# A change to a kernel

A Trainium2 kernel in raw Bass. Each change is traced through the code before it is run; then its result is given, and at the end why.

## The inputs

From the reference program:

~~~python
kernel_name = 'mk_conv_seq_d2_conv_nhwc128_r2_6e53fd'
~~~

The reference program's inputs, by name, type and shape:

~~~text
x: float32 [1, 256, 256, 64]
L0_conv_mask: float32 [1, 256, 256]
L0_conv_ln_w: float32 [64]
L0_conv_ln_b: float32 [64]
L0_conv_W_ap: float32 [64, 64]
L0_conv_b_ap: float32 [64]
L0_conv_W_ag: float32 [64, 64]
L0_conv_b_ag: float32 [64]
L0_conv_W_bp: float32 [64, 64]
L0_conv_b_bp: float32 [64]
L0_conv_W_bg: float32 [64, 64]
L0_conv_b_bg: float32 [64]
L0_conv_W_z: float32 [64, 64]
L0_conv_b_z: float32 [64]
L1_conv_ln1_w: float32 [64]
L1_conv_ln1_b: float32 [64]
L1_conv_left1: float32 [64, 64]
L1_conv_left2: float32 [64, 64]
L1_conv_right1: float32 [64, 64]
L1_conv_right2: float32 [64, 64]
L1_conv_ln2_w: float32 [64]
L1_conv_ln2_b: float32 [64]
L1_conv_out_w: float32 [64, 64]
L1_conv_gate: float32 [64, 64]
~~~

## The kernel

This version passes the check below. Parts that the changes do not touch are left out, as marked.

~~~python
from contextlib import ExitStack
import concourse.bass as bass
from concourse import mybir
F32 = mybir.dt.float32
BF16 = mybir.dt.bfloat16
ALU = mybir.AluOpType
ACT = mybir.ActivationFunctionType
P = 128
C = 64
N = 256
HALVES = N // P
EPS = 1e-5
ROOT_C = C ** 0.5
# ... lines 14 to 36 left out
def chunk_of(k):
# ... lines 38 to 41 left out
    elif k < 6 * CHUNKS:
# ... lines 43 to 51 left out
for _k in range(DIRECT, K_END):
    if _k < 4 * CHUNKS:
        LOAD_OF[_k] = _k
    elif _k < 6 * CHUNKS:
# ... lines 56 to 70 left out
P_LAGS = dict(stats=0, root=0, centre=0, norm=1, turn=1, turn_out=2, mix=2, spread=-1,
              gate=1, gate_out=3, scale=3, load=3, residual=4, store=5, gate_load=-3, project=0, gates=1, make=1)
LATE_Z_LAGS = dict(Z_LAGS, turn_x=4, xt=5, col=5, store=6)
LAGS = {
# ... lines 75 to 84 left out
    "p alone": dict(P_LAGS, centre=1, norm=2, turn=2, turn_out=3, mix=3, spread=0, gate=2, gate_out=3, scale=4,
                    load=3, residual=4, store=5),
}
def schedule():
# ... lines 89 to 102 left out
                {2: (0, 0, 1), 4: (0, 1, 0), 6: (0, 0, 2), 8: (0, 1, 1), 10: (0, 0, 3), 12: (0, 1, 2), 15: (0, 1, 3)})
    for n in range(STEPS):
        tick("x with chunks", X_BASE + n, [64 + 2 * n, 65 + 2 * n])
    contraction(1)
    for n in range(STEPS):
        tick("x with chunks", X_BASE + STEPS + n, [96 + 2 * n, 97 + 2 * n])
    contraction(2)
    for n in range(STEPS):
        tick("x in contraction", X_BASE + 2 * STEPS + n, unit=(3, n))
    for n in range(2 * STEPS):
        tick("x every other tick", X_BASE + 3 * STEPS + n // 2 if n % 2 == 0 else None,
             [128 + 2 * n, 129 + 2 * n], spill=(1, 0, (n - 20) // 3) if n in (20, 23, 26, 29) else None)
    contraction(4, {}, {2 * n: (1, 1, n) for n in range(4)})
    for n in range(STEPS):
        tick("p with chunks", P_BASE + n, [192 + 2 * n, 193 + 2 * n])
    contraction(5)
    for n in range(STEPS):
        tick("p with chunks", P_BASE + STEPS + n, [224 + 2 * n, 225 + 2 * n])
    contraction(6)
    for n in range(STEPS):
        tick("p in contraction", P_BASE + 2 * STEPS + n, unit=(7, n))
    tick("end")
    for n in range(STEPS):
        tick("p alone", P_BASE + 3 * STEPS + n)
    for _ in range(9):
        tick("end")
# ... lines 129 to 134 stand in the diff
    steps, halves, of_half = {}, {}, {}
    for t, (phase, m, hs, _, _) in enumerate(TICKS):
        for stage, lag in LAGS.get(phase, {}).items():
            if stage in ("project", "gates", "make"):
                for h in hs:
                    halves.setdefault((stage, t + lag), []).append(h)
                    of_half[(stage, h)] = t + lag
            elif m is not None:
                steps.setdefault((stage, t + lag), []).append(m)
                of_half[(stage, "step", m)] = t + lag
    return steps, halves, of_half
DUE_STEPS, DUE_HALVES, TICK_OF = due_stages()
for _q in range(3):
    _ahead = next(t for t, tick in enumerate(TICKS) if tick[3] == (_q, UNITS - 4))
    for _m in range(X_BASE + _q * STEPS, X_BASE + _q * STEPS + RING):
        DUE_STEPS[("load", TICK_OF[("load", "step", _m)])].remove(_m)
        DUE_STEPS.setdefault(("load", _ahead + (_q == 0)), []).append(_m)
def due(stage, t, kinds="zxp"):
    return [m for m in DUE_STEPS.get((stage, t), []) if step(m)[0] in kinds]
def due_halves(stage, t):
    return DUE_HALVES.get((stage, t), [])
def unit_at(t):
    return TICKS[t][3] if 0 <= t < T_END else None
POOL_MASKS = 3 * C // 4
MASK_FIRST = 22
# ... lines 160 to 186 left out
    groups, before = 0, {}
# ... lines 188 to 211 left out
def triangle_layers(nc, x, mask, ln_w, ln_b, W_ap, b_ap, W_ag, b_ag, W_bp, b_bp, W_bg, b_bg,
# ... lines 213 to 219 left out
    with ExitStack() as ctx:
        def sb(name, shape, dt=F32):
            return ctx.enter_context(nc.sbuf_tensor(name, shape, dt))
        def sem(name):
            return ctx.enter_context(nc.semaphore(name))
# ... lines 225 to 255 left out
        var = sb("var", [P, 2, COLS])
        ident = sb("ident", [P, P])
        ident_b = sb("ident_b", [P, P], BF16)
        ones_b = sb("ones_b", [P, P], BF16)
        w_both = sb("w_both", [P, 2, 2, 2 * C], BF16)
        w_lhs = [sb("w_lhs0", [P, 2, 2 * C], BF16), w_both[:, :, 0]]
        w_rhs = [sb("w_rhs0", [P, 2, 2 * C], BF16), w_both[:, :, 1]]
        w_gate = sb("w_gate", [P, 2, C], BF16)
        w_out = [sb(f"w_out{n}", [P, P]) for n in range(2)]
        w_pairs = sb("w_pairs", [P, P])
        bz_rows = sb("bz_rows", [P, C], BF16)
        ln2 = sb("ln2", [P, 2])
        c_eps = sb("c_eps", [P, COLS])
        minus_half = sb("minus_half", [P, COLS])
        banks = [ctx.enter_context(nc.psum_tensor(f"bank{n}", [P, 2, 512], F32)) for n in range(2)]
        ps_t = ctx.enter_context(nc.psum_tensor("ps_t", [P, COLS // 2, P], F32))
        ps_w = ctx.enter_context(nc.psum_tensor("ps_w", [P, COLS, C], F32))
        newton_p = ps_w[:, 0:2, :].rearrange("p a c -> p (a c)")[:, 0:8 * COLS].rearrange(
            "p (n s t) -> p n s t", n=4, s=2)
        newton_b = banks[0][:, 0, 0:8 * COLS].rearrange("p (n s t) -> p n s t", n=4, s=2)
        ps_x = ctx.enter_context(nc.psum_tensor("ps_x", [P, 2, COLS, P], BF16))
        ps_g = [ps_x[:, n].bitcast(F32).rearrange("p t c -> p (t c)").rearrange(
            "p (t c) -> p t c", c=C) for n in range(2)]
        first_loaded, loaded = sem("first_loaded"), sem("loaded")
# ... lines 280 to 285 stand in the diff
        chunk_landed = [sem(f"chunk_landed{n}") for n in range(CHUNK_RING)]
        gchunk_landed = [sem(f"gchunk_landed{n}") for n in range(2)]
        gate_spread = sem("gate_spread")
        xt_stored = [sem(f"xt_stored{n}") for n in range(2)]
        col_done = sem("col_done")
        col_stored = [sem(f"col_stored{n}") for n in range(4)]
        spilled = [[sem(f"spilled{n}{kh}") for kh in range(HALVES)] for n in range(2)]
        restored = [sem(f"restored{n}") for n in range(GROUPS_C)]
        stats_done, var_done, rooted = sem("stats_done"), sem("var_done"), sem("rooted")
        newton, rooted_z = sem("newton"), sem("rooted_z")
        centred_v, centred_p = sem("centred_v"), sem("centred_p")
        normed, high_done = sem("normed"), sem("high_done")
        low_v, low_p = sem("low_v"), sem("low_p")
        x_turned, xt_done = sem("x_turned"), sem("xt_done")
        projected, gated, made = sem("projected"), sem("gated"), sem("made")
        masked_p, masked_v = sem("masked_p"), sem("masked_v")
        contracted, quad_done = sem("contracted"), sem("quad_done")
        turned, turned_out = sem("turned"), sem("turned_out")
        mixed, added = sem("mixed"), sem("added")
        gate_mm, gate_sig, scaled, summed = (sem("gate_mm"), sem("gate_sig"), sem("scaled"),
                                             sem("summed"))
        def low_by(m):
            if m < 0:
                return low_v, START
            return low_p if low_on_pool(m) else low_v, START + LOWERED[m]
        def centred_by(m):
            if m < 0:
                return centred_v, START
            return centred_p if centre_on_pool(m) else centred_v, START + CENTRED[m]
# ... lines 315 to 321 stand in the diff
            return xc[:, m % 2]
        def root_of(m):
            if by_newton(m):
                return newton_of(newton_pair(m))[:, 2 + m // 2 % 2, m % 2]
            return rstd[:, m % 2]
        scratch = quad[:, :, :].rearrange("p j c -> p (j c)")
        at = [0]
        def temp(rows, width):
            at[0] += width
            assert at[0] <= P * C
            return scratch[0:rows, at[0] - width:at[0]]
        resident = {q: memory.bitcast(BF16).rearrange("p (g j r) -> p g j r", g=GROUPS, j=P)
                    for q, memory in ((0, operand["lhs"][:, 1].rearrange("p c j -> p (c j)")), (2, scratch))}
        cols_staged = [opair[:, :, :].rearrange("p n k -> p (n k)").bitcast(BF16)]
        cols_staged += [staged[:, n] for n in range(STAGED - 1)]
        OWN_STAGED = Z_LATE
        def sig_both(s):
            return sig[:, s].rearrange("p c t -> p (c t)").rearrange("p (o c t) -> p o c t", o=2, c=C)
        def col_buffer(m):
            if m < OWN_STAGED:
                return chunk[:, (m // 2) % 2, P * COLS * (m % 2):P * COLS * (m % 2 + 1)]
            return cols_staged[(m - OWN_STAGED) % STAGED]
        sets = [
            (w_lhs[0], W_ag, W_ap, b_ag, b_ap, 0), (w_rhs[0], W_bg, W_bp, b_bg, b_bp, 0),
# ... lines 346 to 348 left out
        raw = [temp(C, C if s[2] is None else 2 * C) for s in sets]
        scaled_w = [temp(C, C if s[2] is None else 2 * C) for s in sets]
        bias_row = [temp(1, 2 * C) if s[3] is not None else None for s in sets]
        norm_w = [temp(C, 1) for _ in range(2)]
        norm_b = [temp(C, 1) for _ in range(2)]
        fold = temp(C, P)
        put_bias = [temp(C, P) for _ in range(2)]
        bz = temp(P, C)
        bz_rest = [temp(P, C) for _ in range(2)]
        bz_part = [temp(P, C // 2).bitcast(BF16) for _ in range(3)]
        prep_ps = [ps_t[:, 0], banks[0][:, 1, 0:2 * C], ps_t[:, 1], ps_t[:, 2], ps_t[:, 3]]
# ... lines 360 to 371 left out
        def set_loads(n):
            dst, wg, wv, bg, bv, layer = sets[n]
            todo = [(raw[n][:, 0:C], wg)]
            if wv is not None:
                todo.append((raw[n][:, C:2 * C], wv))
            if bg is not None:
                todo += [(bias_row[n][:, 0:C], row(bg)), (bias_row[n][:, C:2 * C], row(bv))]
            return todo
        def norm_loads(n):
            w, b = ((ln_w, ln_b), (ln1_w, ln1_b))[n]
            return [(norm_w[n], column(w)), (norm_b[n], column(b))]
        FIRST_SET, OTHER_SETS = 1, (0, 2, 3, 4)
# ... lines 384 to 387 left out
        for n, v in enumerate((ln2_w, ln2_b)):
            act_loads += [(ln2[h * C:(h + 1) * C, n:n + 1], column(v)) for h in range(2)]
        act_loads.append((bz, row(b_z).broadcast_to([P, C])))
# ... lines 391 to 394 left out
        LOADED = 16 * (len(loads) + len(act_loads) + len(loads_diag))
# ... lines 396 to 401 left out
        def _(sp):
# ... lines 403 to 415 left out
            def load_chunk(n):
# ... lines 417 to 422 left out
                elif n >= DIRECT + CHUNK_RING:
# ... lines 424 to 496 left out
            for t in range(T_END):
# ... lines 498 to 500 left out
                if t == 1:
                    for dst, src in loads:
                        sp.dma_start(dst, src).then_inc(loaded, 16)
                if t == 3:
                    sp.wait_ge(zeroed, 1)
                    for dst, src in loads_diag:
                        sp.dma_start(dst, src).then_inc(loaded, 16)
# ... lines 508 to 529 left out
        def _(pool):
            g = nc.gpsimd
            for s in (centred_p, low_p, summed, var_done, rooted):
                pool.sem_inc(s, START)
            g.memset(ident[:, :], 0.0).then_inc(idents, 1)
            for w in (*w_out, w_pairs):
                last = g.memset(w[:, :], 0.0)
            last.then_inc(zeroed, 1)
            g.memset(minus_half[:, :], -0.5)
            g.memset(c_eps[:, :], C * EPS).then_inc(idents, 1)
            g.memset(ones_b[:, :], 1.0)
            pool.wait_ge(idents, 2)
            g.affine_select(out=ident[:, :], in_=ident[:, :], compare_op=ALU.not_equal, fill=1.0,
                            base=0, pattern=[[-1, P]], channel_multiplier=1).then_inc(idents, 1)
            chain = [0]
            def link(ins):
                chain[0] += 1
                ins.then_inc(prep_p, 1)
                pool.wait_ge(prep_p, chain[0])
            g.memset(fold, 0.0)
            for put in put_bias:
                g.memset(put, 0.0)
            link(g.memset(bz_rows[:, :], 0.0))
            pool.wait_ge(idents, 3)
            for h in range(2):
                last = g.tensor_scalar(fold[:, h * C + 1:(h + 1) * C], ident[0:C, 1:C], ROOT_C, None, ALU.mult)
            link(last)
# ... lines 557 to 577 stand in the diff
                g.tensor_tensor(part, part, table[:, kh, 0:P].unsqueeze(1).broadcast_to([P, 4, P]),
                                ALU.mult).then_inc(masked_p, 1)
            def root(m):
                if m - 2 >= X_BASE:
                    pool.wait_ge(normed, after(m - 2))
                pool.wait_ge(stats_done, after(m))
                g.tensor_tensor(var[:, m % 2], stats[:, m % 4, :, 2], c_eps[:, :], ALU.add).then_inc(var_done, 1)
                pool.wait_ge(var_done, after(m - X_BASE))
                g.tensor_tensor(rstd[:, m % 2], var[:, m % 2], minus_half[:, :], ALU.pow
                                ).then_inc(rooted, 1)
            def centre(m):
                kind, _, _, c0 = step(m)
                h = m % 2
                pool.wait_ge(stats_done, after(m))
                if m - 2 >= P_BASE:
                    pool.wait_ge(turned, after(m - X_BASE - 2))
                else:
                    pool.wait_ge(*low_by(m - 2))
                if m >= LAST_BASE:
                    g.tensor_tensor(xc[:, h].rearrange("p t (g c) -> p t g c", c=CG), quadrant(7)[:, c0:c0 + COLS],
                                    stats[:, m % 4, :, 1:2].unsqueeze(3).broadcast_to([P, COLS, GROUPS_C, CG]),
                                    ALU.subtract).then_inc(centred_p, 1)
                    return
                src, lo = (quadrant(4)[:, c0:c0 + COLS], 0) if kind == "p" else (xin[:, m % RING], 1)
                g.tensor_tensor(xc[:, h, :, lo:], src[:, :, lo:],
                                stats[:, m % 4, :, 1:2].broadcast_to([P, COLS, C - lo]),
                                ALU.subtract).then_inc(centred_p, 1)
            def low(m):
                h = m % 2
                pool.wait_ge(high_done, after(m))
                g.tensor_tensor(split[:, h, :, 1, 1:], xc[:, h, :, 1:], split[:, h, :, 0, 1:],
                                ALU.subtract).then_inc(low_p, 1)
            def add_residual(m):
                pool.wait_ge(scaled, after(m - P_BASE))
                pool.wait_ge(x_landed[m % RING], 16 * (m // RING + 1))
                g.tensor_tensor(xin[:, m % RING], xin[:, m % RING], gt[:, m % 2], ALU.add
                                ).then_inc(summed, 1)
            for t in range(T_END):
                for m in due("low", t):
                    if low_on_pool(m):
                        low(m)
                for n in pool_masks_at(t):
                    mask_operand(n)
                for m in due("centre", t):
                    if centre_on_pool(m):
# ... lines 623 to 630 stand in the diff
        @block.scalar
        def _(act):
            a = nc.scalar
            for s in (high_done, xt_done, col_done, gated, quad_done, turned_out, gate_sig,
                      gate_spread):
                act.sem_inc(s, START)
            for dst, src in act_loads:
                act.dma_start(dst, src).then_inc(loaded, 16)
            act.wait_ge(idents, 3)
            def prepare_first():
                act.wait_ge(prep_p, 1)
                act.wait_ge(first_loaded, FIRST_LOADED)
                a.activation(put_bias[0][:, 0:1], norm_b[0], ACT.Copy)
                a.activation(scaled_w[FIRST_SET], raw[FIRST_SET], ACT.Copy, scale=norm_w[0]).then_inc(prep_a, 1)
# ... lines 645 to 668 stand in the diff
                act.wait_ge(made, after(h - 2))
                if together(h):
                    v = banks[s][:, :, :].rearrange("p b (t o c) -> p o c (b t)", o=2, c=2 * C)
                    a.activation(sig_both(s), v[:, :, 0:C, :], ACT.Sigmoid).then_inc(gated, 1)
                    return
                v = banks[s][:, :, :].rearrange("p b (t c) -> p c (b t)", c=2 * C)
                a.activation(sig[:, s], v[:, 0:C, :], ACT.Sigmoid).then_inc(gated, 1)
            def high(m):
                h = m % 2
                act.wait_ge(normed, after(m))
                act.wait_ge(x_turned, after(m - 2))
                a.activation(split[:, h, :, 0, 1:], normed_of(m)[:, :, 1:], ACT.Copy
                             ).then_inc(high_done, 1)
            def turn_out(m):
                o = m - X_BASE
                act.wait_ge(turned, after(o))
                act.wait_ge(mixed, after(o - pairs_of_buffers(m)))
                if o == 0:
                    act.wait_ge(col_stored[OWN_STAGED % 4], 16 * STEPS // 2)
                if m == PAIRED:
                    act.wait_ge(masked_v, 3 * UNITS)
                if m < P_BASE:
                    a.activation(opair_of(m), ps_t[:, :, :], ACT.Copy).then_inc(turned_out, 1)
                else:
                    a.activation(opair_of(m), ps_t[:, :, :], ACT.Identity, scale=ln2[:, 0:1],
                                 bias=ln2[:, 1:2]).then_inc(turned_out, 1)
            def xt_out(m):
                h, pair, q, c0 = m % 2, m // 2, m // STEPS, step(m)[3]
# ... lines 697 to 703 stand in the diff
                    dst = xt[:, pair % 2, :, COLS * h:COLS * (h + 1), :]
                    if n >= 2:
                        act.wait_ge(xt_stored[pair % 2], 16 * (n // 2))
                a.activation(dst.rearrange("p g j r -> p j g r"),
                             ps_x[:, h].rearrange("p j (g r) -> p j g r", r=GRP), ACT.Copy
                             ).then_inc(xt_done, 1)
            def col_out(m):
                act.wait_ge(x_turned, after(m))
                if m >= OWN_STAGED:
                    if m - STAGED >= OWN_STAGED:
                        act.wait_ge(col_stored[m % 4], 16 * ((m - STAGED - 2 * STEPS) // 4 + 1))
                elif m - 4 >= 2 * STEPS:
                    act.wait_ge(col_stored[m % 4], 16 * ((m - 4 - 2 * STEPS) // 4 + 1))
                else:
                    act.wait_ge(projected, after(m - 4))
                a.activation(col_buffer(m).rearrange("p (j r) -> p j r", r=P), ps_x[:, m % 2], ACT.Copy
                             ).then_inc(col_done, 1)
            def gate_out(m):
                n, h = m - P_BASE, m % 2
                act.wait_ge(gate_mm, after(n))
                act.wait_ge(summed, after(n - 2))
                if n < 2:
                    act.wait_ge(x_turned, after(P_BASE - 1))
                a.activation(gt[:, h], ps_g[h], ACT.Sigmoid).then_inc(gate_sig, 1)
            def spread_gate(m):
# ... lines 729 to 733 left out
                a.activation(by_vector(gspread[w % 2]), by_group(gchunk_of(w)), ACT.Copy).then_inc(gate_spread, 1)
            def fill_quadrant(e):
# ... lines 736 to 746 left out
                else:
                    dst = quadrant(7)[:, :, n] if q == 7 else quadrant(q)[:, :, n * CG:(n + 1) * CG]
                    src = src.rearrange("p c j -> p j c")
                a.activation(dst, src, ACT.Copy).then_inc(quad_done, 1)
            for t in range(T_END):
                unit = unit_at(t - 1)
                if unit and unit[1] % 2 and unit[0] in VECTOR_MASKS:
                    fill_quadrant(GROUPS_C * unit[0] + unit[1] // 2)
                for m in due("xt", t):
                    xt_out(m)
                for m in due("turn_out", t):
                    if m >= LAST_BASE:
                        turn_out(m)
                for m in due("gate_out", t):
                    gate_out(m)
                if unit and unit[1] % 2 and unit[0] not in VECTOR_MASKS:
                    fill_quadrant(GROUPS_C * unit[0] + unit[1] // 2)
                for m in due("col", t):
                    col_out(m)
                for h in due_halves("gates", t):
                    gates(h)
                for m in due("high", t):
                    high(m)
                if t == 0:
# ... lines 771 to 781 stand in the diff
                        turn_out(m)
                for m in due("spread", t):
                    if m % 2 == 0:
                        spread_gate(m)
        @block.vector
        def _(dve):
            v = nc.vector
            for s in (stats_done, rooted_z, centred_v, normed, low_v, made, added, scaled):
                dve.sem_inc(s, START)
            for h in range(2):
                v.memset(split[:, h, :, 0, 0:1], 1.0)
                v.memset(split[:, h, :, 1, 0:1], 0.0)
            dve.wait_ge(idents, 3)
            v.tensor_copy(ident_b[:, :], ident[:, :]).then_inc(basics, 1)
            def keep_first():
# ... lines 797 to 811 stand in the diff
                if first_after_contraction(h):
                    dve.wait_ge(contracted, after(GROUPS_BEFORE[h] - 1))
                if h // 2 == 2 * CHUNKS:
                    dve.wait_ge(spilled[0][0], 16 * 4)
                if h // 2 == 2 * CHUNKS + GROUPS:
                    dve.wait_ge(spilled[0][1], 16 * 4)
                if h // 2 == 6 * CHUNKS:
                    dve.wait_ge(spilled[1][0], 16 * 4)
                if h // 2 == 6 * CHUNKS + GROUPS:
                    dve.wait_ge(spilled[1][1], 16 * 4)
                dve.wait_ge(gated, after(h))
                if h // 2 == 4 * CHUNKS:
                    dve.wait_ge(turned, after(3 * STEPS - 1))
                if together(h):
                    v0 = GRP * group + h % 4 * (COLS // 2)
                    for o, name in enumerate(("lhs", "rhs")):
                        ps = banks[s][:, :, :].rearrange("p b (t o c) -> p o c (b t)", o=2, c=2 * C)
                        last = v.tensor_tensor(operand_of(1, name, other)[:, :, v0:v0 + COLS // 2],
                                               ps[:, o, C:2 * C, :], sig_both(s)[:, o], ALU.mult)
                    last.then_inc(made, 1)
                    return
                dst = operand_of(layer, op, other)[:, :, GRP * group + COLS * s:GRP * group + COLS * (s + 1)]
                ps = banks[s][:, :, :].rearrange("p b (t c) -> p c (b t)", c=2 * C)
                v.tensor_tensor(dst, ps[:, C:2 * C, :], sig[:, s], ALU.mult).then_inc(made, 1)
            def mask_unit(q, u):
# ... lines 837 to 843 stand in the diff
            def statistics(m):
                kind, _, _, c0 = step(m)
                h = m % 2
                dve.wait_ge(*centred_by(m - 4))
                if m - 4 < X_BASE or m - 4 >= LAST_BASE:
                    dve.wait_ge(rooted_z, after(newton_pair(m - 4)))
                elif m - 4 < LAST_BASE:
                    dve.wait_ge(var_done, after(m - 4 - X_BASE))
                if kind == "z":
                    dve.wait_ge(x_landed[m % RING], 16 * (m // RING + 1))
                if kind == "x":
                    dve.wait_ge(added, after(m - X_BASE))
                if kind == "p":
                    dve.wait_ge(quad_done, after(GROUPS_C * (5 + (m - P_BASE) // STEPS) - 1))
                for c in range(0, COLS, 2):
                    if c:
                        root_in_gap()
                    if m >= LAST_BASE:
                        src = quadrant(7)[:, c0 + c:c0 + c + 2].rearrange("p a g c -> p g c a")
                    elif kind == "p":
                        src = quadrant(4)[:, c0 + c:c0 + c + 2].rearrange("p a c -> p c a")
                    else:
                        src = xin[:, m % RING, c:c + 2, :].rearrange("p a c -> p c a")
                    last = v.bn_stats(stats[:, m % 4, c:c + 2, :].rearrange("p a s -> p (a s)"), src)
# ... lines 868 to 909 left out
                                           ).then_inc(rooted_z, 1)
            def root_in_gap():
                if unfinished:
                    pair, n = unfinished.pop()
                    root(pair, n)
                    if n < 9:
                        unfinished.append((pair, n + 1))
            def add(m):
                dve.wait_ge(mixed, after(m - X_BASE))
                dve.wait_ge(x_landed[m % RING], 16 * (m // RING + 1))
                v.tensor_tensor(xin[:, m % RING], xin[:, m % RING], ps_w[:, :, :], ALU.add
                                ).then_inc(added, 1)
            def centre(m):
                kind, _, _, c0 = step(m)
                h = m % 2
                if m - 2 >= P_BASE:
                    dve.wait_ge(turned, after(m - X_BASE - 2))
                else:
                    dve.wait_ge(*low_by(m - 2))
                dve.wait_ge(stats_done, after(m))
                src, lo = (quadrant(4)[:, c0:c0 + COLS], 0) if kind == "p" else (xin[:, m % RING], 1)
                v.tensor_tensor(xc[:, h, :, lo:], src[:, :, lo:],
                                stats[:, m % 4, :, 1:2].broadcast_to([P, COLS, C - lo]),
                                ALU.subtract).then_inc(centred_v, 1)
# ... lines 934 to 940 stand in the diff
                                root_of(m).unsqueeze(2).broadcast_to([P, COLS, C - lo]),
                                ALU.mult).then_inc(normed, 1)
            def low(m):
                h = m % 2
                dve.wait_ge(high_done, after(m))
                v.tensor_tensor(split[:, h, :, 1, 1:], normed_of(m)[:, :, 1:], split[:, h, :, 0, 1:],
                                ALU.subtract).then_inc(low_v, 1)
            def scale(m):
                n, h = m - P_BASE, m % 2
                dve.wait_ge(gate_sig, after(n))
                dve.wait_ge(mixed, after(m - X_BASE))
                v.tensor_tensor(gt[:, h], ps_w[:, :, :], gt[:, h], ALU.mult).then_inc(scaled, 1)
            for t in range(T_END):
                halves = due_halves("make", t)
                begun_earlier = [pair for pair, n in unfinished]
                root_in_gap()
                unit = unit_at(t)
                if unit and unit[0] in VECTOR_MASKS and 0 < unit[1] < UNITS - 1:
                    mask_unit(unit[0], unit[1] + 1)
                    root_in_gap()
                for h in halves[:-1]:
                    make(h)
                    root_in_gap()
                for m in due("stats", t):
# ... lines 965 to 978 left out
                for m in due("scale", t):
                    scale(m)
                    root_in_gap()
                for m in due("norm", t, "p"):
                    while unfinished and by_newton(m) and unfinished[0][0] == newton_pair(m):
                        root_in_gap()
                    normalise(m)
                    root_in_gap()
                for m in due("low", t, "z"):
                    if not low_on_pool(m):
                        low(m)
                        root_in_gap()
                for m in due("norm", t, "z"):
                    while unfinished and unfinished[0][0] == m // 2:
                        root_in_gap()
                    normalise(m)
                    root_in_gap()
                for m in due("centre", t):
                    if not centre_on_pool(m):
                        centre(m)
                for m in due("add", t):
                    add(m)
                for m in due("norm", t, "x"):
                    normalise(m)
                while unfinished and unfinished[0][0] in begun_earlier:
                    root_in_gap()
                for m in due("low", t, "x"):
                    if not low_on_pool(m):
# ... lines 1007 to 1014 stand in the diff
            for s in (x_turned, projected, contracted, turned, mixed, gate_mm):
                pe.sem_inc(s, START)
            pe.wait_ge(basics, 1)
            def prepare(n):
                w = C if sets[n][2] is None else 2 * C
                dst = prep_ps[n][:, 0:w]
                mm(dst, fold, scaled_w[n], start=True, stop=False)
                last = mm(dst, put_bias[sets[n][5]], raw[n], start=False, stop=sets[n][3] is None)
                if sets[n][3] is not None:
                    last = mm(dst, ident[0:1, :], bias_row[n], start=False, stop=True)
                return last
            def prepare_first():
                pe.wait_ge(prep_p, 3)
# ... lines 1028 to 1041 stand in the diff
                                                   mask_kj[:, ih, kh * P:(kh + 1) * P], ident[:, :])
                last.then_inc(prep_pe, 1)
            def project(h):
                k, s = h // 2, h % 2
                layer, op, kind, half, group, other = chunk_of(k)
# ... lines 1047 to 1053 stand in the diff
                elif k < DIRECT:
                    pe.wait_ge(xt_done, after(STEPS * (2 * other + 1) - 1))
                    buf = resident[2 * other]
                else:
                    n = LOAD_OF[k]
                    pe.wait_ge(chunk_landed[n % CHUNK_RING], 16 * ring_uses(n))
                    buf = chunk[:, n % CHUNK_RING]
                pe.wait_ge(made, after(h - 2))
                if first_after_contraction(h):
                    pe.wait_ge(quad_done, after(GROUPS_BEFORE[h] - 2 + s))
                if together(h):
                    ps = banks[s][:, :, :].rearrange("p b (t c) -> p (b t) c", c=4 * C)
                    for n in range(COLS // 2):
                        vec = h % 4 * (COLS // 2) + n
                        x_vec = buf.rearrange("p (j r) -> p j r", r=GRP)[:, :, vec]
                        mm(ps[:, n, :], x_vec, w_both[:, 0].rearrange("p o c -> p (o c)"), start=True, stop=False)
                        last = mm(ps[:, n, :], x_vec, w_both[:, 1].rearrange("p o c -> p (o c)"),
                                  start=False, stop=True)
                    last.then_inc(projected, 1)
                    return
                w = (w_lhs if op == "lhs" else w_rhs)[layer]
                ps = banks[s][:, :, :].rearrange("p b (t c) -> p (b t) c", c=2 * C)
                for n in range(COLS):
                    vec = COLS * s + n
                    if CHUNKS <= k < DIRECT:
                        x_vec = buf[:, group, :, vec]
                    elif kind == "row":
# ... lines 1081 to 1123 left out
            def mix(m):
# ... lines 1125 to 1127 left out
                if m < P_BASE:
# ... lines 1129 to 1131 left out
                    mm(ps_w[:, :, :], ones_b[:, :],
                       bz_rows[:, :].unsqueeze(1).broadcast_to([P, COLS, C]), start=True, stop=True)
# ... lines 1134 to 1154 left out
                    pe.wait_ge(xt_done, after(P_BASE - 1))
                pe.wait_ge(gate_spread, after(n // 2))
                pe.wait_ge(gate_sig, after(n - 2))
                for c in range(COLS):
                    x_vec = gspread[(n // 2) % 2].rearrange("p (j r) -> p j r", r=P)[:, COLS * h + c, :]
                    mm(ps_g[h][:, c, :], x_vec, w_gate[:, 0, :], start=True, stop=False)
                    last = mm(ps_g[h][:, c, :], x_vec, w_gate[:, 1, :], start=False, stop=True)
                last.then_inc(gate_mm, 1)
            for t in range(T_END):
                unit = unit_at(t)
                if unit and unit[0] in VECTOR_MASKS:
                    contract(*unit)
                for m in due("turn_x", t):
                    turn_x(m)
                for m in due("gate", t):
                    gate_product(m)
                if unit and unit[0] not in VECTOR_MASKS:
                    contract(*unit)
                for h in due_halves("project", t):
                    project(h)
                for m in due("turn", t, "x"):
                    turn(m)
                for m in due("mix", t):
                    mix(m)
                for m in due("turn", t, "p"):
# ... lines 1180 to 1188 stand in the diff
        'L0_conv_b_bg', 'L0_conv_W_z', 'L0_conv_b_z', 'L1_conv_ln1_w', 'L1_conv_ln1_b',
        'L1_conv_left1', 'L1_conv_left2', 'L1_conv_right1', 'L1_conv_right2', 'L1_conv_ln2_w',
        'L1_conv_ln2_b', 'L1_conv_out_w', 'L1_conv_gate']
_OUTS = [((1, 256, 256, 64), 'float32')]
def kernel(**inputs):
    import numpy as _np
    import concourse.bacc as _bacc
    from concourse import mybir as _mybir
    from concourse.bass_utils import run_bass_kernel_spmd as _run
    nc = _bacc.Bacc("TRN2", target_bir_lowering=False, num_devices=1, dynamic_dma_scratch_size=2048)
    arrays, args = {}, []
    for name in _INS:
        a = _np.ascontiguousarray(inputs[name])
        arrays[f"in_{name}_dram"] = a
        args.append(nc.dram_tensor(f"in_{name}_dram", a.shape, _mybir.dt.from_np(a.dtype), kind="ExternalInput").ap())
    for i, (shape, dtype) in enumerate(_OUTS):
        dt = _mybir.dt.from_np(_np.dtype(dtype))
        args.append(nc.dram_tensor(f"out_{i}_dram", shape, dt, kind="ExternalOutput").ap())
    triangle_layers(nc, *args)
    r = _run(nc, [arrays], core_ids=[0])
    got = tuple(r.results[0][f"out_{i}_dram"] for i in range(len(_OUTS)))
    return got[0]
~~~

## The check

Each version is built for the chip and then run in the instruction-level simulator with its race detector on. The run must end, and the outputs must be finite and agree with the reference within bounds. A version can fail by a data race, a semaphore race, a deadlock, NaN or inf, wrong values, a read of memory that it has not written, or a refusal by the build. The simulator fills memory that was never written with NaN and refuses most reads of bytes that still belong to an earlier tile.

## Change 1, to the kernel above

~~~diff
--- before.py
+++ after.py
@@ -129,6 +129,7 @@
     return ticks
 Z_HALF, Z_LATE = 52, 56
 OTHERS_AT = 7
+OTHERS_DONE = OTHERS_AT + 9
 TICKS = schedule()
 T_END = len(TICKS)
 def due_stages():
@@ -280,6 +281,7 @@
         zeroed = sem("zeroed")
         idents, basics = sem("idents"), sem("basics")
         prep_p, prep_a, prep_pe = sem("prep_p"), sem("prep_a"), sem("prep_pe")
+        scaled_a, kept_a, masks_turned = sem("scaled_a"), sem("kept_a"), sem("masks_turned")
         ready = sem("ready")
         x_landed = [sem(f"x_landed{n}") for n in range(RING)]
         x_stored = [sem(f"x_stored{n}") for n in range(RING)]
@@ -315,7 +317,7 @@
         def newton_of(pair):
             return newton_p if 2 * pair < X_BASE else newton_b
         normed_p = ps_t[:, :, :].rearrange("p n (a c) -> p (n a) c", c=C)
-        NORMED_P = OTHERS_AT + 7
+        NORMED_P = OTHERS_DONE + 5
         def normed_of(m):
             if NORMED_P <= m < X_BASE and not low_on_pool(m):
                 return normed_p
@@ -557,21 +559,23 @@
             for h in range(2):
                 last = g.memset(fold[0:1, h * C + 1:(h + 1) * C], -ROOT_C)
             link(last)
-            def prepare_bias():
-                pool.wait_ge(loaded, LOADED)
-                link(g.tensor_copy(bz_part[0], bz))
-                link(g.tensor_tensor(bz_rest[0], bz, bz_part[0], ALU.subtract))
-                link(g.tensor_copy(bz_part[1], bz_rest[0]))
-                link(g.tensor_tensor(bz_rest[1], bz_rest[0], bz_part[1], ALU.subtract))
-                link(g.tensor_copy(bz_part[2], bz_rest[1]))
-                for n in range(3):
-                    last = g.tensor_copy(bz_rows[32 * n:32 * n + 1, :], bz_part[n][32 * n:32 * n + 1, :])
-                link(last)
+            def prepare_bias(n):
+                if n == 0:
+                    pool.wait_ge(loaded, LOADED)
+                if n % 2 == 0:
+                    link(g.tensor_copy(bz_part[n // 2], bz if n == 0 else bz_rest[n // 2 - 1]))
+                elif n < 5:
+                    link(g.tensor_tensor(bz_rest[n // 2], bz if n == 1 else bz_rest[0], bz_part[n // 2],
+                                         ALU.subtract))
+                else:
+                    for i in range(3):
+                        last = g.tensor_copy(bz_rows[32 * i:32 * i + 1, :], bz_part[i][32 * i:32 * i + 1, :])
+                    link(last)
             def mask_operand(n):
                 kh, c = n // (C // 4) % 2, 4 * (n % (C // 4))
                 op, table = ("rhs", mask_kj) if n < 2 * C // 4 else ("lhs", mask_ki)
                 if n == 0:
-                    pool.wait_ge(prep_a, 5)
+                    pool.wait_ge(masks_turned, 1)
                 if c == 0:
                     pool.wait_ge(made, after(CHUNKS * (n // (C // 4) + 1) - 1))
                 part = operand[op][:, kh, c:c + 4, :]
@@ -623,8 +627,8 @@
                         centre(m)
                 for m in due("residual", t):
                     add_residual(m)
-                if t == OTHERS_AT + 1:
-                    prepare_bias()
+                if OTHERS_AT <= t < OTHERS_AT + 6:
+                    prepare_bias(t - OTHERS_AT)
                 for m in due("root", t):
                     if not by_newton(m):
                         root(m)
@@ -645,24 +649,23 @@
             def keep_first():
                 act.wait_ge(prep_pe, 1)
                 a.activation(sets[FIRST_SET][0][:, 0, :], prep_ps[FIRST_SET], ACT.Copy).then_inc(prep_a, 1)
-            def prepare_others():
-                act.wait_ge(loaded, LOADED)
-                a.activation(put_bias[1][:, 0:1], norm_b[1], ACT.Copy)
-                a.activation(ln2[:, 0:1], ln2[:, 0:1], ACT.Copy, scale=ROOT_C)
-                for n in OTHER_SETS:
-                    last = a.activation(scaled_w[n], raw[n], ACT.Copy, scale=norm_w[sets[n][5]])
-                last.then_inc(prep_a, 1)
-            def keep_others():
-                act.wait_ge(prep_pe, 2)
-                for n in OTHER_SETS:
-                    w = C if sets[n][2] is None else 2 * C
-                    last = a.activation(sets[n][0][:, 0, :], prep_ps[n][:, 0:w], ACT.Copy)
-                last.then_inc(prep_a, 1)
+            def prepare_other(i):
+                n = OTHER_SETS[i]
+                if i == 0:
+                    act.wait_ge(loaded, LOADED)
+                    a.activation(put_bias[1][:, 0:1], norm_b[1], ACT.Copy)
+                    a.activation(ln2[:, 0:1], ln2[:, 0:1], ACT.Copy, scale=ROOT_C)
+                a.activation(scaled_w[n], raw[n], ACT.Copy, scale=norm_w[sets[n][5]]).then_inc(scaled_a, 1)
+            def keep_other(i):
+                n = OTHER_SETS[i]
+                act.wait_ge(prep_pe, 2 + i)
+                w = C if sets[n][2] is None else 2 * C
+                a.activation(sets[n][0][:, 0, :], prep_ps[n][:, 0:w], ACT.Copy).then_inc(kept_a, 1)
             def keep_masks():
-                act.wait_ge(prep_pe, 3)
+                act.wait_ge(prep_pe, 2 + len(OTHER_SETS))
                 a.activation(mask_ki[:, 0, :], ps_t[:, 0:2, :].rearrange("p a b -> p (a b)"), ACT.Copy)
                 a.activation(mask_ki[:, 1, :], ps_t[:, 2:4, :].rearrange("p a b -> p (a b)"), ACT.Copy
-                             ).then_inc(prep_a, 1)
+                             ).then_inc(masks_turned, 1)
             def gates(h):
                 s = h % 2
                 act.wait_ge(projected, after(h))
@@ -697,7 +700,7 @@
                 n = (rows_through(m) - 1) // 2
                 act.wait_ge(x_turned, after(m))
                 if m == 2 * STEPS:
-                    act.wait_ge(ready, 2)
+                    act.wait_ge(ready, 1 + len(OTHER_SETS))
                 if q in resident:
                     dst = resident[q][:, :, c0:c0 + COLS, :]
                 else:
@@ -771,11 +774,12 @@
                     prepare_first()
                 if t == 2:
                     keep_first()
-                if t == OTHERS_AT:
-                    prepare_others()
-                if t == OTHERS_AT + 2:
-                    keep_others()
-                if t == OTHERS_AT + 4:
+                for i in range(len(OTHER_SETS)):
+                    if t == OTHERS_AT + 2 * i:
+                        prepare_other(i)
+                    if t == OTHERS_AT + 2 * i + 2:
+                        keep_other(i)
+                if t == OTHERS_DONE + 3:
                     keep_masks()
                 for m in due("turn_out", t):
                     if m < LAST_BASE:
@@ -797,15 +801,14 @@
                 w = sets[FIRST_SET][0]
                 dve.wait_ge(prep_a, 2)
                 v.tensor_tensor(w[:, 1, :], prep_ps[FIRST_SET], w[:, 0, :], ALU.subtract).then_inc(ready, 1)
-            def keep_others():
-                dve.wait_ge(prep_a, 4)
-                for n in OTHER_SETS:
-                    w = C if sets[n][2] is None else 2 * C
-                    if n == OTHER_SETS[-1]:
-                        dve.wait_ge(prep_p, 9)
-                    last = v.tensor_tensor(sets[n][0][:, 1, :], prep_ps[n][:, 0:w], sets[n][0][:, 0, :],
-                                           ALU.subtract)
-                last.then_inc(ready, 1)
+            def keep_other(i):
+                n = OTHER_SETS[i]
+                w = C if sets[n][2] is None else 2 * C
+                dve.wait_ge(kept_a, i + 1)
+                if i == len(OTHER_SETS) - 1:
+                    dve.wait_ge(prep_p, 9)
+                v.tensor_tensor(sets[n][0][:, 1, :], prep_ps[n][:, 0:w], sets[n][0][:, 0, :],
+                                ALU.subtract).then_inc(ready, 1)
             def make(h):
                 layer, op, kind, half, group, other = chunk_of(h // 2)
                 s = h % 2
@@ -837,7 +840,7 @@
                 op, low_kh, high_kh = VECTOR_MASKS[q]
                 table, half = (mask_ki, P * (q == 1)) if op == "lhs" else (mask_kj, P)
                 dve.wait_ge(made, after(2 * NEEDS[q] - 1))
-                dve.wait_ge(prep_a, 5)
+                dve.wait_ge(masks_turned, 1)
                 part = operand[op][:, low_kh:high_kh, CG // 2 * u:CG // 2 * (u + 1), :]
                 v.tensor_tensor(part, part, table[:, low_kh:high_kh, half:half + P].unsqueeze(2).broadcast_to(
                     [P, high_kh - low_kh, CG // 2, P]), ALU.mult).then_inc(masked_v, 1)
@@ -934,7 +937,7 @@
             def normalise(m):
                 h, lo = m % 2, 0 if m >= P_BASE else 1
                 if NORMED_P <= m < NORMED_P + 2:
-                    dve.wait_ge(prep_a, 5)
+                    dve.wait_ge(masks_turned, 1)
                 dve.wait_ge(*centred_by(m))
                 dve.wait_ge(*((rooted_z, after(newton_pair(m))) if by_newton(m) else (rooted, after(m - X_BASE))))
                 v.tensor_tensor(normed_of(m)[:, :, lo:], xc[:, h, :, lo:],
@@ -1007,8 +1010,9 @@
                         low(m)
                 if t == 2:
                     keep_first()
-                if t == OTHERS_AT + 2:
-                    keep_others()
+                for i in range(len(OTHER_SETS)):
+                    if t == OTHERS_AT + 2 * i + 3:
+                        keep_other(i)
         @block.tensor
         def _(pe):
             mm = nc.tensor.matmul
@@ -1028,14 +1032,13 @@
                 pe.wait_ge(prep_a, 1)
                 pe.wait_ge(first_loaded, FIRST_LOADED)
                 prepare(FIRST_SET).then_inc(prep_pe, 1)
-            def prepare_others():
-                pe.wait_ge(prep_a, 3)
-                pe.wait_ge(loaded, LOADED)
-                for n in OTHER_SETS:
-                    last = prepare(n)
-                last.then_inc(prep_pe, 1)
+            def prepare_other(i):
+                pe.wait_ge(scaled_a, i + 1)
+                if i == 0:
+                    pe.wait_ge(loaded, LOADED)
+                prepare(OTHER_SETS[i]).then_inc(prep_pe, 1)
             def turn_masks():
-                pe.wait_ge(ready, 2)
+                pe.wait_ge(ready, 1 + len(OTHER_SETS))
                 for kh in range(HALVES):
                     for ih in range(HALVES):
                         last = nc.tensor.transpose(ps_t[:, 2 * kh + ih, :],
@@ -1047,7 +1050,7 @@
                 if h == 0:
                     pe.wait_ge(ready, 1)
                 if h == 2 * CHUNKS:
-                    pe.wait_ge(ready, 2)
+                    pe.wait_ge(ready, 1 + len(OTHER_SETS))
                 if k < CHUNKS:
                     pe.wait_ge(col_done, after(h))
                     buf = chunk[:, k % 2]
@@ -1180,9 +1183,10 @@
                     turn(m)
                 if t == 1:
                     prepare_first()
-                if t == OTHERS_AT + 1:
-                    prepare_others()
-                if t == OTHERS_AT + 4:
+                for i in range(len(OTHER_SETS)):
+                    if t == OTHERS_AT + 2 * i + 1:
+                        prepare_other(i)
+                if t == OTHERS_DONE + 2:
                     turn_masks()
 _INS = ['x', 'L0_conv_mask', 'L0_conv_ln_w', 'L0_conv_ln_b', 'L0_conv_W_ap', 'L0_conv_b_ap',
         'L0_conv_W_ag', 'L0_conv_b_ag', 'L0_conv_W_bp', 'L0_conv_b_bp', 'L0_conv_W_bg',
~~~

### Trace

1. The hunks in order.
- `OTHERS_DONE = OTHERS_AT + 9` = 16.
- New semaphores `scaled_a`, `kept_a`, `masks_turned`.
- `NORMED_P` moves from 14 to 21, the step from which normed values go to `normed_p`, a view of `ps_t`, where `low_on_pool` is false.
- Pool `prepare_bias(n)`: six links, one per call; `bz`, `bz_part`, `bz_rest`, `bz_rows`, `prep_p`.
- Pool `mask_operand` waits `masks_turned` 1, not `prep_a` 5.
- Pool loop: `prepare_bias` at ticks 7 to 12.
- ACT `prepare_other(i)`, `keep_other(i)`, `keep_masks`: `scaled_w`, `prep_ps`, `scaled_a`, `kept_a`, `prep_pe`, `masks_turned`.
- ACT `xt_out`: `ready` 2 becomes 5.
- ACT loop: prepare at 7, 9, 11, 13; keep at 9, 11, 13, 15; masks at 19.
- DVE `keep_other(i)`: `kept_a`, `prep_p`, `ready`.
- DVE `mask_unit` and `normalise` wait `masks_turned`.
- DVE loop: keep at 10, 12, 14, 16.
- PE `prepare_other(i)`, `turn_masks`, `project`: `scaled_a`, `prep_pe`, `ready` 5.
- PE loop: prepare at 8, 10, 12, 14; `turn_masks` at 18.

2. Semaphore totals. `prep_a` now ends at 2, and the remaining printed waits ask for 1 and 2. `scaled_a` and `kept_a` count 1 to 4, all from ACT. `prep_pe` counts 1 (first set), 2 to 5 (others), 6 (`turn_masks`). `keep_other(i)` waits `2 + i` = 2 to 5 and `keep_masks` waits `2 + len(OTHER_SETS)` = 6. `ready` counts 1 + 4 = 5, all from DVE, matching the three new waits. Each counter has one producing engine, so each value names one instruction.

3. `prepare_bias` by hand. n=0 copies `bz` to `bz_part[0]`. n=1 gives `bz_rest[0] = bz - bz_part[0]`. n=2 copies `bz_rest[0]` to `bz_part[1]`. n=3 gives `bz_rest[1] = bz_rest[0] - bz_part[1]`. n=4 copies `bz_rest[1]` to `bz_part[2]`. n=5 fills rows 0, 32, 64 of `bz_rows`. This is the old sequence. `link` waits on `prep_p` after each piece, and 3 + 6 = 9 agrees with `dve.wait_ge(prep_p, 9)`, reached in Pool tick 12, before DVE tick 16.

4. Where each set lands. `OTHER_SETS = (0, 2, 3, 4)` and `prep_ps` give i=0 `ps_t[:, 0]`, i=1 `ps_t[:, 1]`, i=2 `ps_t[:, 2]`, i=3 `ps_t[:, 3]`. Since `ps_t` is `[P, COLS // 2, P]` and the masks fill indices 0 to 3, `COLS` is 8 if those are all its indices; `col_buffer` and `banks` agree, as 8 × 2C = 1024 = 2 × 512. So `ps_t` holds 4 × 128 × 4 = 2048 bytes per partition, exactly one bank, and the four slices are 512-byte quarters of it. Each `prepare` writes all 128 partitions, because `fold` has P columns.

5. Old ordering in that bank. PE wrote all four sets, then raised `prep_pe` to 2. ACT read all four after that wait, then raised `prep_a` to 4. DVE read all four after `dve.wait_ge(prep_a, 4)`, and PE came back only after `ready` 2. One engine at a time used the bank.

6. New ordering. Does anything keep PE's write of set i+1 apart from the readers of set i?
- ACT tick 9: i=0 runs `keep_other(0)`, reading `ps_t[:, 0]` after `prep_pe` 2; i=1 then runs `prepare_other(1)`, raising `scaled_a` to 2.
- PE tick 10: `pe.wait_ge(scaled_a, i + 1)` with value 2, then three or fewer matmuls into `ps_t[:, 1]`. The increment follows ACT's read in ACT's stream, which at most separates PE from ACT.
- DVE tick 10, at the end: `dve.wait_ge(kept_a, i + 1)` with value 1, then `tensor_tensor` reads `ps_t[:, 0]`.
- `prepare_other` holds no wait on `ready`. Any other DVE counter PE waits on by tick 10 (`made`, `low_v`) must be raised in an earlier position than DVE's last instruction of tick 10, unless the schedule lets PE depend on later DVE ticks, which the tick scheme of lagged stages does not show.
- DVE waits only for `kept_a` 1, which follows `prep_pe` 2, not 3.

Both accesses are released within one ACT instruction of each other and neither waits for the other.

7. Later trips. ACT tick 11 reads `ps_t[:, 1]` after `prep_pe` 3, with no wait on `ready` 2, so no `ready` wait orders it against DVE's read of `ps_t[:, 0]`. PE tick 12 writes `ps_t[:, 2]` while DVE tick 12 reads `ps_t[:, 1]`. PE tick 14 writes `ps_t[:, 3]` while DVE tick 14 reads `ps_t[:, 2]`. The last read, DVE tick 16, has no PE partner until tick 18.

8. Do disjoint columns excuse it? The Trainium skill, "PSUM — Partial Sum Buffer", states that two engines on one bank and quadrant collide even at different addresses, that readers then get wrong data, and that guards must go by bank and quadrant. The byte ranges are disjoint, but the bank and all four quadrants are shared. The PE-write against DVE-read pair in step 6 is a bank conflict that no semaphore orders.

9. The written-bits. Each `prepare` opens with `start=True`, which by the same page clears bits and not data over the bank. The earlier group is already complete, since the same page says matmuls complete in program order, so the stored sets survive.

10. Masks. `turn_masks` waits `ready` 5, so all DVE reads, and through `kept_a` all ACT reads, are complete before the transposes overwrite `ps_t`. `keep_masks` waits `prep_pe` 6; the readers of `mask_ki` wait `masks_turned`. This chain is closed.

11. `NORMED_P`. The wait in `normalise(21)` needs ACT tick 19. The old gap was step 14 against tick 11, three; the new one is step 21 against tick 19, two. `Z_LAGS` and the first ticks of `schedule` are left out, so whether ACT can reach tick 19 first cannot be traced. The same holds for the tick of `mask_operand(0)` beyond `MASK_FIRST = 22`.

12. Scratch lifetime. `raw`, `scaled_w`, `bz`, `bz_rest` and `bz_part` live in `scratch`, overwritten as `resident[2]` from `m == 2 * STEPS`. The wait `ready` 5 covers PE's reads through `kept_a` and Pool's through `prep_p` 9. The wait cycle ACT, PE, ACT, DVE always points to an earlier tick, so these new waits form no deadlock. Engines and operand memories are unchanged, with one PSUM input per DVE instruction.

13. Weighing. The unordered pair in `ps_t` at tick 10, PE writing set 2 while DVE reads set 0, is met first and recurs at ticks 12 and 14. It stands on printed lines alone. A deadlock around step 21 is only possible and would come later. The forecast is a data race in the form of a PSUM bank conflict.

Verdict before the run: it fails with a data race (chance of passing: 27 in 100).

### Result

The version failed with a data race.

~~~text
PsumBankConflict: PSUM bank conflict (core 0): PE WRITE(ps_t) and the earlier DVE READ(ps_t) both use PSUM bank 4, partitions 0-31, and nothing orders them: the earlier instruction is DVE instruction #119 and engine PE is only synchronized with DVE instructions through #117.
Prior Instruction I-5671 : DVE TensorTensor wait:S[kept_a]>=1 out=[dt.bfloat16@w_lhs0_set+128:[[256, 128], [1, 128]]] in=[dt.float32@ps_t_set:[[512, 128], [1, 128]], dt.bfloat16@w_lhs0_set:[[256, 128], [1, 128]]] op=AluOpType.subtract  update:S[ready]++1
Current Instruction I-9914 :  PE Matmult wait:S[scaled_a]>=2 out=[dt.float32@ps_t_set+128:[[512, 128], [1, 128]]] in=[dt.float32@quad_set+832:[[8192, 64], [1, 128]], dt.float32@quad_set+1412:[[8192, 64], [1, 128]]] start_tensor_calc=True stop_tensor_calc=False tile_size=(64, 128) tile_position=(0, 0) 
~~~

## Trying a fix

Step 6 found it: DVE #119, released by `kept_a` 1, reads set 0 in bank 4 while PE, synchronized only through #117 and released by `scaled_a` 2, writes `ps_t_set+128`. `prepare_other(i)` must wait `ready` `1 + i`, which also orders step 7's pairs.

~~~diff
--- before.py
+++ after.py
@@ -1035,4 +1035,5 @@
             def prepare_other(i):
                 pe.wait_ge(scaled_a, i + 1)
+                pe.wait_ge(ready, 1 + i)
                 if i == 0:
                     pe.wait_ge(loaded, LOADED)
~~~

`ready` reaches `1 + i` when DVE has kept set `i - 1`, so PE's next write follows that read, and ACT's next read follows through `prep_pe`. The new wait joins the ends of PE and DVE in the same tick, 10, 12 and 14; PE has issued the tick's printed stages by then, so a cycle is unlikely. The left-out `Z_LAGS` still leave step 21's wait for `masks_turned`, and a hidden second fault, unproved. Chance of passing: 84 in 100.

The patched version failed with a data race.

~~~text
RaceCondition: Serialization hazard (Pool instruction with Q7 core 2 reading SBUF partitions 32-47 then Pool instruction with Q7 core 0 reading SBUF partitions 32-47): the earlier instruction is Pool instruction #43 and engine Pool is only synchronized with Pool instructions through #42 when the current instruction issues; two Q7 cores both reading, or both writing, the same 16 SBUF partitions at the same time can corrupt data and hang the Pool engine (seen on trn2 hardware). Make the Pool engine wait for the earlier instruction's completion before it issues the current one.
Earlier instruction:
I-1587 :  PL TensorTensor wait:S[low_p]>=9 out=[dt.float32@xc_set+513:[[1024, 128], [64, 8], [1, 63]]] in=[dt.float32@xin_set+1537:[[2048, 128], [64, 8], [1, 63]], dt.float32@stats_set+73:[[96, 128], [3, 8], [0, 63]]] op=AluOpType.subtract  update:S[centred_p]++1
Current instruction:
[cut]
~~~

### A second try, on top of the first

The first fault is gone; another that it hid shows. The current instruction is cut. Earlier Pool #43 is `centre`'s subtract, core 2 reading partitions 32-47 of `xin_set`. The current one is likely `prepare_bias(5)`'s copy at `i` = 1: it starts at partition 32, so core 0 reads partitions 32-47. Formerly the link on `bz_part[2]` came directly before the row copies, and its `prep_p` wait covered every earlier Pool instruction. The hunk's `if OTHERS_AT <= t < OTHERS_AT + 6:` puts a tick between them, so `centre` enters after #42, the last one waited for. A Pool completion wait directly before the copies is a repair. Calling piece 5 straight after piece 4 supplies it with the existing link; no other printed piece starts above partition 0.

~~~diff
--- before.py
+++ after.py
@@ -628,6 +628,8 @@
                 for m in due("residual", t):
                     add_residual(m)
-                if OTHERS_AT <= t < OTHERS_AT + 6:
+                if OTHERS_AT <= t < OTHERS_AT + 5:
                     prepare_bias(t - OTHERS_AT)
+                if t == OTHERS_AT + 4:
+                    prepare_bias(5)
                 for m in due("root", t):
                     if not by_newton(m):
~~~

In tick 11 piece 4's link waits for its own completion, and nothing from another stage enters before the row copies, so `centre` is covered. The three copies all run on core 0, and the closing link orders what follows. `prep_p` still reaches 9, one tick sooner, before DVE tick 16. The remaining risk is a further hidden fault, chiefly from step 21 on, with `normed_p`, whose ticks rest on left-out lines. Chance of passing: 86 in 100.

The patched version passed the check.

The run confirms both repairs together, though not on a chip. It supports the "likely" of the second try, which rests also on left-out lags. The patch cures both faults and gives up two things: the overlap of PE's write of a set with DVE's keep of the one before, and a tick of its own for piece 5. The wait for `i` = 0 orders nothing that these reads need. Step 21 raised no deadlock.

## Why change 1 failed

The rule that decides the first fault is in the message and in the Trainium skill, "PSUM — Partial Sum Buffer": two engines on one bank and quadrant collide even at disjoint columns, which raises an error and corrupts reads. A chip would be harmed whenever the two overlap (not run). Before the change PE wrote all four sets before `prep_pe` 2, DVE read after `prep_a` 4, and `turn_masks` waited for `ready` 2.

The second fault has its own rule, given in its message: two Q7 cores must not both read, or both write, the same 16 SBUF partitions at the same time. Cores are counted from the start partition of the operand, so a copy that starts at partition 32 puts core 0 where a full-height instruction has core 2. The hazard is real on trn2.

The trace in hindsight. Step 6 decided the first fault, with step 4's count of one 2048-byte bank and step 8's rule. Step 13 overstates in saying that the pair stands on printed lines alone: step 4 inferred `COLS` = 8, which the row of 512 in the message confirms, and step 6's claim about other DVE counters rested on left-out schedule lines, which "through #117" against #119 settles. Step 7's pair of ACT's read against DVE's read was not reported; the patched version orders it through `ready` and `prep_pe`.

The trace missed the second fault. Step 3 rightly found the old sequence of pieces, but did not ask which Pool instructions now come between them, nor which cores the row copies use. Step 11 left step 21 open; the patched version keeps `NORMED_P` = 21 and `keep_masks` at ACT tick 19, and ended without deadlock.

To carry over. When a batch that used one PSUM bank an engine at a time is split into pipelined pieces, check that the write of piece i+1 waits for every engine's read of piece i, and that reads by two engines are ordered too. Disjoint columns of one bank and quadrant do not separate them. Check also what now runs between the pieces on their own engine: where two Pool instructions start at different partitions and different cores would both read, or both write, the same 16 partitions, even in different tensors, the later one needs a wait that covers the completion of the earlier one. The three row copies need none between them, because core 0 runs them all.
